# Filler transposes on the tensor engine at start-up and before the expert blocks, with a semaphore that starts the second batch

A Trainium2 kernel in raw Bass, reviewed for correctness before it was run.

## The reference

~~~python
import numpy as np
import jax
import jax.numpy as jnp
def _softmax(x, axis=-1):
    return jax.nn.softmax(x, axis=axis)
def _gelu(x):
    return jax.nn.gelu(x, approximate=True)
def _silu(x):
    return jax.nn.silu(x)
def _sigmoid(x):
    return jax.nn.sigmoid(x)
def _layernorm(x, axis=-1, eps=1e-05):
    m = jnp.mean(x, axis=axis, keepdims=True)
    v = jnp.var(x, axis=axis, keepdims=True)
    return (x - m) / jnp.sqrt(v + eps)
def _scatter_add(tgt, idx, src, axis=0):
    return tgt.at[idx].add(src)
def _segment_sum(src, seg, n):
    return jax.ops.segment_sum(src, seg, n)
kernel_name = 'mk_seq_preln_d1_jaxref_r8_7dae99'
def setup_inputs(seed: int=0):
    np.random.seed(seed)
    _w = jnp.asarray
    def _L0_attn_setup():
        import jax, jax.numpy as jnp
        import numpy as np
        import math
        DIM_EMB = 128
        DIM_QK = 128
        DIM_V = 128
        NORM_FACT = 1.0 / math.sqrt(DIM_EMB)
        key = jax.random.key(seed)
        k0, k1, k2, k3 = jax.random.split(key, 4)
        x = jax.random.normal(k0, (4, 512, DIM_EMB), dtype=jnp.float32)
        s = 1.0 / math.sqrt(DIM_EMB)
        Wq = jax.random.uniform(k1, (DIM_QK, DIM_EMB), jnp.float32, -s, s)
        Wk = jax.random.uniform(k2, (DIM_QK, DIM_EMB), jnp.float32, -s, s)
        Wv = jax.random.uniform(k3, (DIM_V, DIM_EMB), jnp.float32, -s, s)
        return {'x': x, 'Wq': Wq, 'Wk': Wk, 'Wv': Wv}
    _L0_attn_in = _L0_attn_setup()
    def _L0_ffn_setup():
        import jax, jax.numpy as jnp
        import numpy as np
        B, S, D, E = (4, 256, 128, 8)
        H = 2 * D
        key = jax.random.key(seed)
        ks = jax.random.split(key, 7)
        s_d = 1.0 / np.sqrt(D)
        s_h = 1.0 / np.sqrt(H)
        return {'x': jax.random.normal(ks[0], (B, S, D), dtype=jnp.float32), 'w_router': jax.random.normal(ks[1], (D, E), dtype=jnp.float32) * s_d, 'b_router': jnp.zeros((E,), dtype=jnp.float32), 'w1': jax.random.normal(ks[2], (E, D, H), dtype=jnp.float32) * s_d, 'b1': jnp.zeros((E, H), dtype=jnp.float32), 'w2': jax.random.normal(ks[3], (E, H, D), dtype=jnp.float32) * s_h, 'b2': jnp.zeros((E, D), dtype=jnp.float32)}
    _L0_ffn_in = _L0_ffn_setup()
    _d = {'L0_attn_x': _L0_attn_in['x'], 'L0_attn_Wq': _L0_attn_in['Wq'], 'L0_attn_Wk': _L0_attn_in['Wk'], 'L0_attn_Wv': _L0_attn_in['Wv'], 'L0_ffn_w_router': _L0_ffn_in['w_router'], 'L0_ffn_b_router': _L0_ffn_in['b_router'], 'L0_ffn_w1': _L0_ffn_in['w1'], 'L0_ffn_b1': _L0_ffn_in['b1'], 'L0_ffn_w2': _L0_ffn_in['w2'], 'L0_ffn_b2': _L0_ffn_in['b2']}
    _x0 = _d['L0_attn_x']
    _d['L0_attn_x'] = jax.random.normal(jax.random.fold_in(jax.random.key(seed), 1), (4, 1024, 128), dtype=_x0.dtype)
    del _x0
    return _d
def reference(L0_attn_x, L0_attn_Wq, L0_attn_Wk, L0_attn_Wv, L0_ffn_w_router, L0_ffn_b_router, L0_ffn_w1, L0_ffn_b1, L0_ffn_w2, L0_ffn_b2):
    def _L0_attn_ref(x, Wq, Wk, Wv):
        import jax, jax.numpy as jnp
        import numpy as np
        import math
        DIM_EMB = 128
        DIM_QK = 128
        DIM_V = 128
        NORM_FACT = 1.0 / math.sqrt(DIM_EMB)
        q = jnp.einsum('bne,de->bnd', x, Wq)
        k = jnp.einsum('bne,de->bnd', x, Wk)
        v = jnp.einsum('bne,de->bnd', x, Wv)
        logits = jnp.einsum('bnd,bmd->bnm', q, k)
        score = jax.nn.softmax(logits, axis=-1) * NORM_FACT
        att = jnp.einsum('bnm,bmv->bnv', score, v)
        return att
    def _L0_ffn_ref(x, w_router, b_router, w1, b1, w2, b2):
        import jax, jax.numpy as jnp
        import numpy as np
        B, S, D, E = (4, 256, 128, 8)
        H = 2 * D
        scores = jax.nn.softmax(x @ w_router + b_router, axis=2)
        expert_probs = jnp.max(scores, axis=2)
        expert_idx = jnp.argmax(scores, axis=2)
        h = jax.nn.relu(jnp.einsum('bsd,edh->ebsh', x, w1) + b1[:, None, None, :])
        y = jnp.einsum('ebsh,ehd->ebsd', h, w2) + b2[:, None, None, :]
        onehot = jax.nn.one_hot(expert_idx, E, dtype=x.dtype)
        out = jnp.einsum('ebsd,bse->bsd', y, onehot)
        return out * expert_probs[..., None]
    x = L0_attn_x
    x = x + _L0_attn_ref(_layernorm(x, axis=-1), L0_attn_Wq, L0_attn_Wk, L0_attn_Wv)
    x = x + _L0_ffn_ref(_layernorm(x, axis=-1), L0_ffn_w_router, L0_ffn_b_router, L0_ffn_w1, L0_ffn_b1, L0_ffn_w2, L0_ffn_b2)
    return x
_drawn_inputs = setup_inputs
def setup_inputs(seed=0):
    import zlib
    import numpy as np
    out = dict(_drawn_inputs(seed))
    spreads = {'L0_ffn_b_router': (0.0, 0.1), 'L0_ffn_b1': (0.0, 0.305), 'L0_ffn_b2': (0.0, 0.1)}
    factors = {}
    for name, (base, spread) in spreads.items():
        noise = np.random.default_rng([zlib.crc32(name.encode()), seed]).standard_normal(out[name].shape)
        drawn = base * np.exp(spread * noise) if base else spread * noise
        out[name] = jnp.asarray(drawn.astype(out[name].dtype))
    for name, factor in factors.items():
        out[name] = (out[name] * factor).astype(out[name].dtype)
    return out
~~~

## The kernel before

This version passed the check below.

Parts that the change does not touch are left out, as marked.

~~~python
from contextlib import ExitStack
import concourse.bass as bass
from concourse import mybir
F32 = mybir.dt.float32
F32R = mybir.dt.float32r
BF16 = mybir.dt.bfloat16
I32 = mybir.dt.int32
ACT = mybir.ActivationFunctionType
ALU = mybir.AluOpType
AX = mybir.AxisListType
P = 128
EPS = 1e-5
ROUTE_STEPS = 20
def build_layer(nc, x, Wq, Wk, Wv, w_router, b_router, w1, b1, w2, b2, out):
    B, N, D = x.shape
    E, _, H = w1.shape
    T = 4
    G = T * P
    GROUPS = B * N // G
    PER_BATCH = N // G
    KC = N // P
    HC = H // P
    NORM = float(D) ** -0.5
    BLOCKS = (B * N - E) // P + E
    ROW = 2 * D + 4
    C_PROB, C_TOKEN, C_EXPERT = 2 * D, 2 * D + 1, 2 * D + 2
    NO_TOKEN = 1 << 20
    RING = 8
    BLOCKS_PEELED = 2 * RING - 1
    assert (BLOCKS - BLOCKS_PEELED) % RING == 0
    assert D == P and PER_BATCH == 2 and KC == 2 * T
    x_rows = x.rearrange("b n d -> (b n) d")
    x_tiles = x_rows.rearrange("(t p) d -> p t d", p=P)
    out_rows = out.rearrange("b n d -> (b n) d")
    table = nc.dram_tensor("expert_rows", (BLOCKS * P, ROW), F32, kind="Internal").ap()
    table_blocks = table.rearrange("(n p) c -> n p c", p=P)
    with ExitStack() as ctx:
        def sb(name, shape, dt=F32):
            return ctx.enter_context(nc.sbuf_tensor(name, shape, dt))
        def sem(name):
            return ctx.enter_context(nc.semaphore(name))
        x_all = sb("x_all", [P, GROUPS * T, D])
        keysT = sb("keysT", [P, 2, B * N], F32R)
        values = sb("values", [P, KC, D])
        probs = sb("probs", [P, 2 * T * N])
        qT = sb("qT", [P, 2, 2, G], F32R)
        probsT = sb("probsT", [P, 2, G])
        xn = sb("xn", [P, 2, T, D])
        mixedT = sb("mixedT", [P, 2, G])
        pay = sb("pay", [P, 2, T, ROW])
        pay_i = pay[:, :, :, :].bitcast(I32)
        xn2T = sb("xn2T", [P, G])
        w1_sb = sb("w1_sb", [P, E, H])
        w2_sb = sb("w2_sb", [P, E, HC, D])
        b1_rep = sb("b1_rep", [P, E, H])
        b2_rep = sb("b2_rep", [P, E, D])
        wq_sb = sb("wq_sb", [P, D])
        wk_sb = sb("wk_sb", [P, D])
        wv_sb = sb("wv_sb", [P, D])
        wvT = sb("wvT", [P, D])
        m_hl = sb("m_hl", [P, 2, D], F32R)
        wr_sb = sb("wr_sb", [P, E])
        br_rep = sb("br_rep", [P, E])
        ident = sb("ident", [P, P])
        before_f = sb("before_f", [P, P])
        before = sb("before", [P, P], BF16)
        ones = sb("ones", [P, P], BF16)
        descend = sb("descend", [P, E])
        steps128 = sb("steps128", [P, T, E])
# ... lines 70 to 118 left out
        block_y = [carve(D) for _ in range(2)]
        block_out = [carve(D) for _ in range(RING)]
        ps_s = [ctx.enter_context(nc.psum_tensor(f"ps_s{n}", [P, N], F32)) for n in range(2)]
        ps_t = [ctx.enter_context(nc.psum_tensor(f"ps_t{n}", [P, G], F32)) for n in range(2)]
        ps_u = ctx.enter_context(nc.psum_tensor("ps_u", [P, G], F32))
        ps_m = ctx.enter_context(nc.psum_tensor("ps_m", [P, G], F32))
        x_in = [sem(f"x_in{n}") for n in range(3)]
        qk_in = sem("qk_in")
        v_in = sem("v_in")
        router_in = sem("router_in")
        experts_in = sem("experts_in")
        consts = sem("consts")
        half_ready = sem("half_ready")
        passed = sem("passed")
        pads_ready = sem("pads_ready")
        ident_ready = sem("ident_ready")
        m_psum = sem("m_psum")
        m_hi = sem("m_hi")
        m_lo = sem("m_lo")
        wvT_psum = sem("wvT_psum")
        wvT_ready = sem("wvT_ready")
        ln1 = sem("ln1")
        scale1 = sem("scale1")
        xn_ready = sem("xn_ready")
        xT_psum = sem("xT_psum")
        xT_hi = sem("xT_hi")
        xT_lo = sem("xT_lo")
        q_psum = sem("q_psum")
        q_hi = sem("q_hi")
        q_lo = sem("q_lo")
        values_in = [sem(f"values_in{n}") for n in range(2)]
        s_psum = sem("s_psum")
        max_ready = sem("max_ready")
        exp_ready = sem("exp_ready")
        weight_ready = sem("weight_ready")
        pT_psum = sem("pT_psum")
        pT_copied = [sem(f"pT_copied{n}") for n in range(2)]
        mixed = sem("mixed")
        mixedT_ready = sem("mixedT_ready")
        att_psum = sem("att_psum")
        x1_ready = sem("x1_ready")
        ln2 = sem("ln2")
        scale2 = sem("scale2")
        xn2_ready = sem("xn2_ready")
        xn2T_psum = sem("xn2T_psum")
        xn2T_ready = sem("xn2T_ready")
        logit_psum = sem("logit_psum")
        pick = sem("pick")
        exps_ready = sem("exps_ready")
        prob_ready = sem("prob_ready")
        chosen_ready = sem("chosen_ready")
        counts_psum = sem("counts_psum")
        counts_ready = sem("counts_ready")
        numbered = sem("numbered")
        route = sem("route")
        rows_out = [sem(f"rows_out{n}") for n in range(2)]
        experts_known = sem("experts_known")
        b_in = [sem(f"b_in{n}") for n in range(RING)]
        b_x_psum = sem("b_x_psum")
        b_xT = sem("b_xT")
        b_token = sem("b_token")
        b_up = sem("b_up")
        b_hidden = sem("b_hidden")
        b_t_psum = sem("b_t_psum")
        b_relu = sem("b_relu")
        b_down = sem("b_down")
        b_biased = sem("b_biased")
        b_done = sem("b_done")
        b_out = [sem(f"b_out{n}") for n in range(RING)]
        def wait(eng, s, value):
            if not isinstance(value, int) or value > 0:
                eng.wait_ge(s, value)
        def apart(eng):
            eng.sem_inc(passed, 1)
        def parts(s, b):
            found = [2 * b + s + d for d in (0, -1, -2, 2, 1)]
            found = [v if not isinstance(v, int) or 0 <= v < GROUPS else None for v in found]
            return found
        def ps_att(r):
            return ps_s[0] if is_last(r) else ps_m
        def is_first(g):
            return isinstance(g, int) and g == 0
        def is_last(r):
            return isinstance(r, int) and r == GROUPS - 1
        LAST = GROUPS + 2
        LOOP_FROM, LOOP_TO = 1, (GROUPS - 2) // 2
        def pipeline(eng, step):
            for i in range(2 * LOOP_FROM):
                step(i % 2, i // 2)
            with eng.Fori(LOOP_FROM, LOOP_TO) as b:
                for s in range(2):
                    step(s, b)
            for i in range(2 * LOOP_TO, LAST):
                step(i % 2, i // 2)
        LN1_STEPS = 2 * T
        LN2_STEPS = 2 * T
        POSITION_STEP = 16
        PICK_STEPS = 6
        CONSTS = 4 + E + T + 1 + 3 + 1
        ps_in = lambda a: (ps_u, ps_m)[a % 2][:, 0:P]
        ps_up = lambda a: ps_s[a % 2][:, 0:H]
        ps_hidden = lambda a: ps_s[a % 2][:, G:G + H]
        ps_down = lambda a: ps_t[a % 2][:, 0:D]
        def number(a, n):
            return a + RING * n
        def uses(a, n):
            return a // RING + n
        def experts_from(engine, at, count):
            cells = experts_of[0:1, bass.ds(at, count)]
            return nc.values_load_multi_w_load_instructions(
                cells, engines=[engine], min_val=0, max_val=E - 1,
                skip_runtime_bounds_check_because="each is an index among E experts, or a padding row's 0")[1]
        def blocks(eng, step, engine=None):
            def rounds(first, last, n):
                at = max(first - 3, 0)
                known = engine and experts_from(engine, number(at, n), last - at)
                for a in range(first, last):
                    step(a, n, known and [known[max(a - d, 0) - at] for d in (3, 2, 1, 0)])
            rounds(0, RING, 0)
            rounds(RING, BLOCKS_PEELED, 0)
            with eng.Fori(0, (BLOCKS - BLOCKS_PEELED) // RING) as n:
                rounds(BLOCKS_PEELED, BLOCKS_PEELED + RING, n)
        block = ctx.enter_context(nc.Block())
        @block.sync
        def _(sp):
            sp.dma_start(x_all[:, 0:T, :], x_tiles[:, 0:T, :]).then_inc(x_in[0], 16)
            sp.dma_start(wq_sb[:, :], Wq).then_inc(qk_in, 16)
            sp.dma_start(wk_sb[:, :], Wk).then_inc(qk_in, 16)
            sp.dma_start(x_all[:, T:2 * T, :], x_tiles[:, T:2 * T, :]).then_inc(x_in[1], 16)
            sp.dma_start(wv_sb[:, :], Wv).then_inc(v_in, 16)
            sp.dma_start(wr_sb[:, :], w_router).then_inc(router_in, 16)
            sp.dma_start(br_rep[:, :], b_router.partition_broadcast(P)).then_inc(router_in, 16)
            sp.dma_start(x_all[:, 2 * T:, :], x_tiles[:, 2 * T:, :]).then_inc(x_in[2], 16)
            def load_values(b):
                for h in range(2):
                    sp.wait_ge(xn_ready, T * (2 * b + h + 1))
                    apart(sp)
                    wait(sp, mixed, KC * (2 * b - 1) + T * h + T)
                    apart(sp)
                    sp.dma_start(values[:, T * h:T * h + T, :], xn[:, h, :, :]).then_inc(values_in[h], 16)
            load_values(0)
            sp.dma_start(w1_sb[:, :, :], w1.rearrange("e d h -> d e h")).then_inc(experts_in, 16)
            for c in range(HC):
                sp.dma_start(w2_sb[:, :, c, :], w2[:, c * P:(c + 1) * P, :].rearrange("e p d -> p e d"))\
                  .then_inc(experts_in, 16)
            sp.dma_start(b1_rep[:, :, :], b1.partition_broadcast(P)).then_inc(experts_in, 16)
            sp.dma_start(b2_rep[:, :, :], b2.partition_broadcast(P)).then_inc(experts_in, 16)
            with sp.Fori(1, B) as b:
                load_values(b)
            for n in range(2):
                sp.wait_ge(rows_out[n], 16 + 16 * T * GROUPS // 2)
            sp.wait_ge(pT_psum, KC * GROUPS)
            first_rows = table_blocks[:, 0, C_EXPERT:C_EXPERT + 1].rearrange("n c -> c n")
            sp.dma_start(experts_of[0:1, :], first_rows.bitcast(I32),
                         allow_slow_non_contiguous=True).then_inc(experts_known, 16)
            def load_block(a, n, _):
                free = number(a, n) + 1 - RING
                wait(sp, b_done, free)
                apart(sp)
                wait(sp, b_token, free)
                apart(sp)
                rows = table_blocks[bass.ds(number(a, n), 1), :, :].rearrange("n p c -> p (n c)")
                sp.dma_start(block_in[a % RING], rows).then_inc(b_in[a % RING], 16)
            blocks(sp, load_block)
            for n in range(RING):
                sp.wait_ge(b_out[n], 16 * len(range(n, BLOCKS, RING)))
        @block.gpsimd
        def _(pool):
            pool.memset(ident[:, :], 0.0).then_inc(ident_ready, 1)
            pool.wait_ge(ident_ready, 1)
            pool.affine_select(out=ident[:, :], in_=ident[:, :], compare_op=ALU.not_equal, fill=1.0,
                               base=0, pattern=[[-1, P]], channel_multiplier=1).then_inc(ident_ready, 1)
            pool.memset(minus_half[:, :], -0.5).then_inc(half_ready, 1)
            pool.wait_ge(half_ready, 1)
            def rsqrt(mv, rstd, shift, step):
                count, base = step
                pool.tensor_scalar(rstd[:, :], mv[:, :, 1], EPS, None, ALU.add).then_inc(count, 1)
                pool.wait_ge(count, base + 1)
                pool.tensor_tensor(rstd[:, :], rstd[:, :], minus_half[:, :], ALU.pow).then_inc(count, 1)
                pool.wait_ge(count, base + 2)
                pool.tensor_tensor(shift[:, :], mv[:, :, 0], rstd[:, :], ALU.mult).then_inc(count, 1)
                pool.wait_ge(count, base + 3)
                apart(pool)
                pool.tensor_scalar(shift[:, :], shift[:, :], -1.0, None, ALU.mult).then_inc(count, 1)
            def scale_rows(k):
                pool.wait_ge(ln1, LN1_STEPS * k + LN1_STEPS)
                wait(pool, xn_ready, T * k)
                apart(pool)
                rsqrt(mv1, rstd1, shift1, (scale1, 4 * k))
            def scale_x1(r):
                pool.wait_ge(ln2, LN2_STEPS * r + LN2_STEPS)
                wait(pool, xn2_ready, T * r)
                apart(pool)
                rsqrt(mv2, rstd2, shift2, (scale2, 4 * r))
            for k in range(2):
                scale_rows(k)
            pool.memset(pad_rows[:, :], 0.0).then_inc(pads_ready, 1)
            pool.wait_ge(pads_ready, 1)
            pool.memset(pad_rows[:, C_TOKEN:C_TOKEN + 1].bitcast(I32), NO_TOKEN).then_inc(pads_ready, 1)
            pool.wait_ge(pads_ready, 2)
            table_columns = table.rearrange("(n p) c -> p n c", p=P)
            for n, (lo, hi) in enumerate(((0, BLOCKS // 2), (BLOCKS // 2, BLOCKS))):
                pool.dma_start(table_columns[:, lo:hi, :],
                             pad_rows[:, :].unsqueeze(1).to_broadcast([P, hi - lo, ROW])).then_inc(rows_out[n], 16)
            pool.memset(before_f[:, :], 1.0).then_inc(consts, 1)
            pool.wait_ge(consts, 1)
            pool.affine_select(out=before_f[:, :], in_=before_f[:, :], compare_op=ALU.is_gt, fill=0.0,
                               base=0, pattern=[[1, P]], channel_multiplier=-1).then_inc(consts, 1)
            pool.wait_ge(consts, 2)
            pool.tensor_copy(before[:, :], before_f[:, :]).then_inc(consts, 1)
            pool.memset(ones[:, :], 1.0).then_inc(consts, 1)
            for e in range(E):
                pool.memset(descend[:, e:e + 1], float(E - e)).then_inc(consts, 1)
            for j in range(T):
                pool.memset(steps128[:, j, :], float(P * j)).then_inc(consts, 1)
            pool.iota(tokens[:, :], pattern=[[P, GROUPS * T]], base=0, channel_multiplier=1).then_inc(consts, 1)
            for state in (cap, nxt, scan):
                pool.memset(state[:], 0.0).then_inc(consts, 1)
            pool.memset(pay[:, :, :, ROW - 1:ROW], 0.0).then_inc(consts, 1)
            pool.wait_ge(consts, CONSTS)
            def number_rows(r, s, b):
                wait(pool, rows_out[s], 16 + (b - 1) * 16 * T)
                apart(pool)
                pool.tensor_copy(pay_i[:, s, :, C_TOKEN], tokens[:, bass.ds(r * T, T)]).then_inc(numbered, 1)
                pool.wait_ge(pick, PICK_STEPS * r + 5)
                apart(pool)
                pool.tensor_scalar(pay_i[:, s, :, C_EXPERT], best_key[:, :], -1.0, float(E),
                                   ALU.mult, ALU.add).then_inc(numbered, 1)
            def scatter_rows(r, s):
                pool.wait_ge(route, ROUTE_STEPS * r + POSITION_STEP)
                apart(pool)
                pool.wait_ge(numbered, 2 * r + 2)
                pool.wait_ge(xn2_ready, T * r + T)
                pool.wait_ge(x1_ready, T * r + T)
                pool.wait_ge(prob_ready, 2 * r + 2)
                apart(pool)
                for j in range(T):
                    pool.indirect_dma_start(
                        out=table[:, :], out_offset=bass.IndirectOffsetOnAxis(ap=position[:, s, j:j + 1], axis=0),
                        in_=pay[:, s, j, :], in_offset=None,
                        bounds_check=BLOCKS * P - 1, oob_is_err=False).then_inc(rows_out[s], 16)
            def step(s, b):
                g, p, r, k, u = parts(s, b)
                if r is not None:
                    scale_x1(r)
                if k is not None:
                    scale_rows(k)
                if r is not None:
                    if is_last(r):
                        scatter_rows(r - 1, 1 - s)
                    number_rows(r, s, b)
                    if g is not None or p is None:
                        scatter_rows(r, s)
                elif s == 1:
                    for n in range(2):
                        pool.wait_ge(rows_out[n], 16)
            pipeline(pool, step)
            def scatter_block(a, n, _):
                pool.wait_ge(b_done, number(a, n) + 1)
                apart(pool)
                pool.wait_ge(b_token, number(a, n) + 1)
                apart(pool)
                pool.indirect_dma_start(
                    out=out_rows, in_=block_out[a % RING], in_offset=None,
                    out_offset=bass.IndirectOffsetOnAxis(
                        ap=block_token[a % RING], axis=0),
                    bounds_check=B * N - 1, oob_is_err=False).then_inc(b_out[a % RING], 16)
            blocks(pool, scatter_block)
        @block.vector
        def _(dve):
            tt = dve.tensor_tensor
            def stats(src, bn, mv, count, base, part):
                if part in (0, None):
                    for j in range(T):
                        dve.bn_stats(out=bn[:, j, :], in_=src(j)).then_inc(count, 1)
                if part in (1, None):
                    for j in range(T):
                        dve.wait_ge(count, base + j + 1)
                        apart(dve)
                        dve.bn_aggr(out=mv[:, j, :], in_=bn[:, j, :]).then_inc(count, 1)
            def stats1_of(k, s, part=None):
                if part in (0, None):
                    if isinstance(k, int) and k < 2:
                        dve.wait_ge(x_in[k], 16)
                    else:
                        dve.wait_ge(x_in[2], 16)
                    wait(dve, scale1, 4 * k)
                stats(lambda j: x_all[:, bass.ds(k * T + j, 1), :].rearrange("p a d -> p (a d)"),
                      stats1, mv1, ln1, LN1_STEPS * k, part)
            def xT_lo_of(k, ps=ps_m):
                dve.wait_ge(xT_hi, k + 1)
                cols = bass.ds(k * G, G)
                tt(keysT[:, 1, cols], ps[:, :], keysT[:, 0, cols].bitcast(F32), ALU.subtract).then_inc(xT_lo, 1)
            def q_lo_of(k, s):
                dve.wait_ge(q_hi, k + 1)
                tt(qT[:, s, 1, :], ps_m[:, :], qT[:, s, 0, :].bitcast(F32), ALU.subtract).then_inc(q_lo, 1)
            stats1_of(0, 0)
# ... lines 416 to 421 left out
            def step(s, b):
                g, p, r, k, u = parts(s, b)
                q = 1 - s
                def row_max(j):
# ... lines 426 to 428 left out
                    wait(dve, exp_ready, T * (g - 2) + j + 1)
                    dve.tensor_reduce(out=neg_max[:, s, j:j + 1], in_=ps_s[j % 2][:, :], axis=AX.X,
                                      op=ALU.max, negate=True).then_inc(max_ready, 1)
                def evacuate(c):
# ... lines 433 to 557 left out
                if r is not None:
                    stats2_of(0)
                    stats2_of(1)
                if is_last(r):
                    for part in range(2):
                        place_rows(r - 1, q, part)
# ... lines 564 to 573 left out
                if r is not None:
                    probability()
                place_now = r is not None and not (g is None and p is not None)
                if place_now:
                    place_rows(r, s, 0)
# ... lines 579 to 611 left out
        def _(act):
# ... lines 613 to 634 left out
            def step(s, b):
                g, p, r, k, u = parts(s, b)
                q = 1 - s
                def exponentials(j):
# ... lines 639 to 641 left out
                    if j == 0:
                        wait(act, pT_psum, KC * (g - 2) + KC)
                        wait(act, weight_ready, 2 * (g - 2) + 2)
                    act.activation(probs_tile(s, j), ps_s[j % 2][:, :], ACT.Exp, bias=neg_max[:, s, j:j + 1],
                                   accum_out=row_sum[:, s, j:j + 1]).then_inc(exp_ready, 1)
                def evacuate(c):
# ... lines 648 to 658 left out
                def mixed_out(v, parity):
                    act.wait_ge(mixed, KC * v + KC)
                    wait(act, att_psum, v)
                    act.copy(mixedT[:, parity, :], ps_u[:, :]).then_inc(mixedT_ready, 1)
                if r is not None and not is_last(r):
                    mixed_out(r, s)
                if is_first(g):
# ... lines 666 to 697 left out
                exponentials(2)
                if k is not None:
                    norm1(k, s, b + 1)
                if g is not None:
                    evacuate(7)
                if r is not None:
                    act.wait_ge(pick, PICK_STEPS * r + 3)
                    wait(act, prob_ready, 2 * r)
                    act.activation(exps[:, :, :], below[:, :, :], ACT.Exp).then_inc(exps_ready, 1)
                    act.wait_ge(counts_psum, r + 1)
                    wait(act, route, ROUTE_STEPS * r)
                    act.copy(counts[:, :, :], ps_m[:, 0:(T + 1) * E].rearrange("p (t e) -> p t e", e=E))\
                       .then_inc(counts_ready, 1)
                exponentials(3)
                if k is not None:
                    xT_hi_of(k)
            pipeline(act, step)
            def transposed(a, n):
                t = number(a, n)
                act.wait_ge(b_x_psum, t + 1)
                wait(act, b_up, t - 1)
                act.copy(block_T[a % 2], ps_in(a)).then_inc(b_xT, 1)
            def tokens_of(a, n):
                act.wait_ge(b_in[a % RING], 16 * (uses(a, n) + 1))
                wait(act, b_out[a % RING], 16 * uses(a, n))
                apart(act)
                act.copy(block_token[a % RING], block_in[a % RING][:, C_TOKEN:C_TOKEN + 1].bitcast(I32))\
                   .then_inc(b_token, 1)
            def relu(a, n):
                t = number(a, n)
                act.wait_ge(b_t_psum, t + 1)
                wait(act, b_down, t - 1)
                act.activation(hiddenT[a % 2], ps_hidden(a), ACT.Relu).then_inc(b_relu, 1)
            def block_step(a, n, _):
                transposed(a, n)
                if a > 1:
                    relu(a - 2, n)
                tokens_of(a, n)
            blocks(act, block_step)
            for a in (BLOCKS - 2, BLOCKS - 1):
                relu(a, 0)
        @block.tensor
        def _(pe):
            HI_LO = ((0, 0), (0, 1), (1, 0))
            def transpose_rows(k, s, ps=ps_m):
                pe.wait_ge(xn_ready, T * k + T)
                for j in range(T):
                    last = pe.transpose(ps[:, j * P:(j + 1) * P], xn[:, s, j, :], ident[:, :])
                last.then_inc(xT_psum, 1)
            def queries(k):
                pe.wait_ge(xT_lo, k + 1)
                for n, (wh, xh) in enumerate(HI_LO):
                    last = pe.matmul(ps_m[:, :], m_hl[:, wh, :], keysT[:, xh, bass.ds(k * G, G)],
                                     start=(n == 0), stop=(n == 2))
                last.then_inc(q_psum, 1)
            pe.wait_ge(qk_in, 32)
            pe.matmul(ps_t[0][:, 0:D], wq_sb[:, :], wk_sb[:, :], start=True, stop=True).then_inc(m_psum, 1)
            pe.wait_ge(ident_ready, 2)
            pe.wait_ge(v_in, 16)
            pe.transpose(ps_t[1][:, 0:D], wv_sb[:, :], ident[:, :]).then_inc(wvT_psum, 1)
            transpose_rows(0, 0)
            pe.wait_ge(m_lo, 1)
            queries(0)
            transpose_rows(1, 1, ps_u)
            def step(s, b):
                g, p, r, k, u = parts(s, b)
                q = 1 - s
                def logits(j):
                    if g is None:
                        return
                    if j == 0:
                        pe.wait_ge(q_lo, g + 1)
                        pe.wait_ge(xT_lo, PER_BATCH * (b + 1))
                    wait(pe, exp_ready, T * g + j - 1)
                    for n, (qh, kh) in enumerate(HI_LO):
                        for h in range(N // G):
                            last = pe.matmul(ps_s[j % 2][:, h * G:(h + 1) * G], qT[:, s, qh, j * P:(j + 1) * P],
                                             keysT[:, kh, bass.ds(b * N + h * G, G)],
                                             start=(n == 0), stop=(n == 2))
                    last.then_inc(s_psum, 1)
                def transposes(c):
                    if p is None:
                        return
                    if c == 0:
                        pe.wait_ge(exp_ready, T * p + T)
                    wait(pe, pT_copied[c % 2], T * p + c // 2)
                    for j in range(T):
                        last = pe.transpose(ps_t[c % 2][:, j * P:(j + 1) * P],
                                            probs_tile(q, j)[:, c * P:(c + 1) * P], ident[:, :])
                    last.then_inc(pT_psum, 1)
                def mix(c):
                    if p is None:
                        return
                    if c % T == 0:
                        pe.wait_ge(values_in[c // T], 16 * (b + 1 - q))
                    if c == 0:
                        wait(pe, mixedT_ready, p)
                    pe.wait_ge(pT_copied[c % 2], T * p + c // 2 + 1)
                    pe.matmul(ps_u[:, :], values[:, c, :], probsT[:, c % 2, :],
                              start=(c == 0), stop=(c == KC - 1)).then_inc(mixed, 1)
                def attend(v, parity):
                    pe.wait_ge(mixedT_ready, v + 1)
                    if is_last(v):
                        pe.wait_ge(exp_ready, T * GROUPS)
                    else:
                        wait(pe, counts_ready, v)
                        pe.wait_ge(xT_lo, k if k is not None else GROUPS)
                    for j in range(T):
                        last = pe.matmul(ps_att(v)[:, j * D:(j + 1) * D],
                                         mixedT[:, parity, j * P:(j + 1) * P], wvT[:, :],
                                         start=True, stop=True)
                    last.then_inc(att_psum, 1)
                def transpose_xn2():
                    pe.wait_ge(xn2_ready, T * r + T)
                    pe.wait_ge(x1_ready, T * r + T)
                    if is_last(r):
                        pe.wait_ge(counts_ready, r)
                    pe.wait_ge(q_lo, GROUPS if u is None else u + 1)
                    for j in range(T):
                        last = pe.transpose(ps_m[:, j * P:(j + 1) * P], pay[:, s, j, 0:D], ident[:, :])
                    last.then_inc(xn2T_psum, 1)
                def router():
# ... lines 820 to 823 left out
                    last.then_inc(logit_psum, 1)
                def count():
                    pe.wait_ge(pick, PICK_STEPS * r + 1)
                    pe.wait_ge(chosen_ready, r + 1)
                    for j in range(T + 1):
                        out_j = ps_m[:, j * E:(j + 1) * E]
                        for i in range(min(j, T)):
                            last = pe.matmul(out_j, ones[:, :], chosen_b[:, i, :], start=(i == 0),
                                             stop=(j == T and i == T - 1))
                        if j < T:
                            last = pe.matmul(out_j, before[:, :], chosen_b[:, j, :], start=(j == 0), stop=True)
# ... lines 835 to 850 left out
                mix(0)
                if r is not None and not is_last(r):
                    attend(r, s)
                transposes(2)
# ... lines 855 to 866 left out
                mix(4)
                if g is None and p is not None:
                    transposes(6)
                    mix(5)
                    transposes(7)
                    mix(6)
                    mix(7)
                    transpose_xn2()
                    attend(p, q)
                    router()
                    count()
                    return
                if r is not None:
                    transpose_xn2()
                transposes(6)
                mix(5)
                if r is not None:
                    router()
                logits(3)
                transposes(7)
                if r is not None:
                    count()
                mix(6)
                if k is not None:
                    if r is not None:
                        pe.wait_ge(counts_ready, r + 1)
                    pe.wait_ge(q_lo, u + 1)
                    transpose_rows(k, s)
                mix(7)
            pipeline(pe, step)
            pe.wait_ge(experts_in, 16 * (3 + HC))
            pe.wait_ge(counts_ready, GROUPS)
            def transpose_block(a, n):
                pe.wait_ge(b_in[a % RING], 16 * (uses(a, n) + 1))
                wait(pe, b_xT, number(a, n) - 1)
                pe.transpose(ps_in(a), block_in[a % RING][:, 0:D], ident[:, :]).then_inc(b_x_psum, 1)
            def up(a, n, expert):
                t = number(a, n)
                pe.wait_ge(b_xT, t + 1)
                wait(pe, b_hidden, t - 1)
                pe.matmul(ps_up(a), block_T[a % 2], w1_sb[:, bass.ds(expert, 1), :].rearrange("p a h -> p (a h)"),
                          start=True, stop=True).then_inc(b_up, 1)
            def transpose_hidden(a, n):
                t = number(a, n)
                pe.wait_ge(b_hidden, t + 1)
                wait(pe, b_relu, t - 1)
                for c in range(HC):
                    last = pe.transpose(ps_hidden(a)[:, c * P:(c + 1) * P], hidden[a % 2][:, c * P:(c + 1) * P],
                                        ident[:, :])
                last.then_inc(b_t_psum, 1)
            def down(a, n, expert):
                t = number(a, n)
                pe.wait_ge(b_relu, t + 1)
                wait(pe, b_biased, t - 1)
                for c in range(HC):
                    last = pe.matmul(ps_down(a), hiddenT[a % 2][:, c * P:(c + 1) * P],
                                     w2_sb[:, bass.ds(expert, 1), c, :].rearrange("p a d -> p (a d)"),
                                     start=(c == 0), stop=(c == HC - 1))
                last.then_inc(b_down, 1)
            pe.wait_ge(experts_known, 16)
            def block_step(a, n, experts):
                transpose_block(a, n)
                if a > 1:
                    transpose_hidden(a - 2, n)
                if a > 2:
                    down(a - 3, n, experts[0])
                up(a, n, experts[3])
            blocks(pe, block_step, mybir.EngineType.PE)
            last = BLOCKS - 1
            experts = experts_from(mybir.EngineType.PE, last - 2, 3)
            transpose_hidden(last - 1, 0)
            down(last - 2, 0, experts[0])
            transpose_hidden(last, 0)
            down(last - 1, 0, experts[1])
            down(last, 0, experts[2])
_INS = ['L0_attn_x', 'L0_attn_Wq', 'L0_attn_Wk', 'L0_attn_Wv', 'L0_ffn_w_router', 'L0_ffn_b_router',
        'L0_ffn_w1', 'L0_ffn_b1', 'L0_ffn_w2', 'L0_ffn_b2']
def kernel(**inputs):
    import numpy as _np
    import concourse.bacc as _bacc
    from concourse import mybir as _mybir
    from concourse.bass_utils import run_bass_kernel_spmd as _run
    nc = _bacc.Bacc("TRN2", target_bir_lowering=False, num_devices=1)
    arrays, args = {}, []
    for name in _INS:
        a = _np.ascontiguousarray(inputs[name])
        arrays[f"in_{name}"] = a
        args.append(nc.dram_tensor(f"in_{name}", a.shape, _mybir.dt.from_np(a.dtype), kind="ExternalInput").ap())
    shape = inputs['L0_attn_x'].shape
    out = nc.dram_tensor("out", shape, _mybir.dt.from_np(_np.dtype("float32")), kind="ExternalOutput").ap()
    build_layer(nc, *args, out)
    r = _run(nc, [arrays], core_ids=[0])
    return r.results[0]["out"]
~~~

## The change

The tensor engine's clock drops when it sits idle, and this kernel leaves it idle twice: while the first rows, weights and layer norm are prepared, and while the routed rows are scattered and the expert table is read back. The change fills those gaps with identity transposes written to a part of `ps_s[1]` that holds nothing live at those moments. A new semaphore, `last_scatters`, is raised by the Pool engine inside the last group's scatter, so that the final batch runs close to the first expert block. The wait on the identity matrix moves to the front because the filler needs it first; the computed values stay the same.

~~~diff
--- before.py
+++ after.py
@@ -10,8 +10,9 @@
 AX = mybir.AxisListType
 P = 128
 EPS = 1e-5
 ROUTE_STEPS = 20
+WARM_START, WARM_NORM, WARM_SPLIT, WARM_TABLE = 14, 24, 14, 22
 def build_layer(nc, x, Wq, Wk, Wv, w_router, b_router, w1, b1, w2, b2, out):
     B, N, D = x.shape
     E, _, H = w1.shape
     T = 4
@@ -170,8 +171,9 @@
         counts_psum = sem("counts_psum")
         counts_ready = sem("counts_ready")
         numbered = sem("numbered")
         route = sem("route")
+        last_scatters = sem("last_scatters")
         rows_out = [sem(f"rows_out{n}") for n in range(2)]
         experts_known = sem("experts_known")
         b_in = [sem(f"b_in{n}") for n in range(RING)]
         b_x_psum = sem("b_x_psum")
@@ -237,8 +239,9 @@
             rounds(0, RING, 0)
             rounds(RING, BLOCKS_PEELED, 0)
             with eng.Fori(0, (BLOCKS - BLOCKS_PEELED) // RING) as n:
                 rounds(BLOCKS_PEELED, BLOCKS_PEELED + RING, n)
+        WARM_AT = H
         block = ctx.enter_context(nc.Block())
         @block.sync
         def _(sp):
             sp.dma_start(x_all[:, 0:T, :], x_tiles[:, 0:T, :]).then_inc(x_in[0], 16)
@@ -356,8 +359,10 @@
                     pool.indirect_dma_start(
                         out=table[:, :], out_offset=bass.IndirectOffsetOnAxis(ap=position[:, s, j:j + 1], axis=0),
                         in_=pay[:, s, j, :], in_offset=None,
                         bounds_check=BLOCKS * P - 1, oob_is_err=False).then_inc(rows_out[s], 16)
+                    if is_last(r) and j == 0:
+                        pool.sem_inc(last_scatters, 1)
             def step(s, b):
                 g, p, r, k, u = parts(s, b)
                 if r is not None:
                     scale_x1(r)
@@ -749,17 +754,24 @@
                 for n, (wh, xh) in enumerate(HI_LO):
                     last = pe.matmul(ps_m[:, :], m_hl[:, wh, :], keysT[:, xh, bass.ds(k * G, G)],
                                      start=(n == 0), stop=(n == 2))
                 last.then_inc(q_psum, 1)
+            def keep_warm(count):
+                for _ in range(count):
+                    pe.transpose(ps_s[1][:, WARM_AT:WARM_AT + P], ident[:, :], ident[:, :])
+            pe.wait_ge(ident_ready, 2)
+            keep_warm(WARM_START)
             pe.wait_ge(qk_in, 32)
             pe.matmul(ps_t[0][:, 0:D], wq_sb[:, :], wk_sb[:, :], start=True, stop=True).then_inc(m_psum, 1)
-            pe.wait_ge(ident_ready, 2)
             pe.wait_ge(v_in, 16)
             pe.transpose(ps_t[1][:, 0:D], wv_sb[:, :], ident[:, :]).then_inc(wvT_psum, 1)
+            keep_warm(WARM_NORM)
             transpose_rows(0, 0)
+            keep_warm(WARM_SPLIT)
             pe.wait_ge(m_lo, 1)
             queries(0)
             transpose_rows(1, 1, ps_u)
+            keep_warm(WARM_SPLIT)
             def step(s, b):
                 g, p, r, k, u = parts(s, b)
                 q = 1 - s
                 def logits(j):
@@ -922,8 +934,10 @@
                     last = pe.matmul(ps_down(a), hiddenT[a % 2][:, c * P:(c + 1) * P],
                                      w2_sb[:, bass.ds(expert, 1), c, :].rearrange("p a d -> p (a d)"),
                                      start=(c == 0), stop=(c == HC - 1))
                 last.then_inc(b_down, 1)
+            pe.wait_ge(last_scatters, 1)
+            keep_warm(WARM_TABLE)
             pe.wait_ge(experts_known, 16)
             def block_step(a, n, experts):
                 transpose_block(a, n)
                 if a > 1:
~~~

## The check

The check is the build for the chip, then a run in the instruction-level simulator with its race detector on. The run must end, and the outputs must be finite and agree with the reference within bounds. The ways it can end:

A. it passes
B. a data race: two accesses to the same memory (SBUF, PSUM or DRAM) that nothing orders, a PSUM bank conflict among them
C. a semaphore race: a wait that different increments can meet, or an increment or clear that is not ordered with a wait and can change what the wait sees
D. deadlock or hang: instructions wait on each other for ever, whether the build finds the cycle, the simulator stops, or the run times out
E. NaN or inf turns up in an output or on the way
F. wrong values: finite, but they differ from the reference by more than the check allows
G. a read of memory that was never written or still holds another tile's data, or an access out of bounds
H. the build refuses the kernel: no space, an operand or instruction that the hardware rules do not allow, or a check of the builder such as low-precision accumulation
I. the chip stops the program with an error

## The review, before the run

**Scratch region.** `ps_s` tensors are `[P, N]` F32 with N = 1024, which is two PSUM banks each. `WARM_AT = H` is 256, so `keep_warm` writes columns 256 to 383, inside the first bank of `ps_s[1]`. The shape is 128 by 128 with F32 in and out, the same form as the existing transposes. No shown code reads these columns as filler.

**Start-up, against the first logits.** The startup code shown uses `ps_t[0]`, `ps_t[1]`, `ps_m` and `ps_u`, not `ps_s[1]`. Its first real writer is `logits(1)` of group 0, on the same engine and later in program order. DVE and ACT read it only behind `s_psum`, which that logits matmul raises. The Trainium skill's PSUM page says matmuls complete in program order, and the old kernel already relies on this where only `last` carries the increment. The filler is therefore ordered before every reader.

**Before the blocks, against the last softmax.** This is the place that deserves the least trust. Group 7's `logits(3)` lands in `ps_s[1]` and is read by DVE's `row_max` and ACT's `exponentials(3)`.
- At i = 8, `transposes(0)` waits for `exp_ready` at T*7+4 = 32.
- `attend(7)` repeats that with `pe.wait_ge(exp_ready, T * GROUPS)`.
- ACT's exponential takes `neg_max` from DVE, so the DVE read precedes it.

Both reads are finished before PE reaches the last batch. The last group's attention output goes to `ps_s[0]`. Counting uses `ps_m`, and PE has also passed `pe.wait_ge(counts_ready, GROUPS)`.

**After the last batch.** `ps_up(1)` is columns 0:256 of the same bank and `ps_hidden(1)` is in the second bank. Both are written later by PE, and their readers wait on `b_up` and `b_t_psum`. No other engine touches the bank while the filler runs.

**Accumulation bits.** A transpose clears written-bits over its bank. No group is open in `ps_s[1]` at any of the five calls. Each later group there begins with `start=True`, from `logits` (n == 0) or from `up`. The groups in `ps_m`, `ps_u` and `ps_t` are in other banks.

**`ident`.** Pool's memset and affine_select bring `ident_ready` to 2, and the moved `pe.wait_ge(ident_ready, 2)` precedes every use. Pool does these first and waits for nothing from PE, so the move adds no cycle. Nothing shown writes `ident` afterwards.

**`last_scatters` count.** `is_last(r)` is true only for the Python integer 7.
- Inside `scatter_rows`, `r` is the parameter, so the deferred call `scatter_rows(r - 1, 1 - s)` sees 6 and does not increment.
- At i = 9, g and p are None and r = 7, so `if g is not None or p is None` admits `scatter_rows(7, 1)`.
- The `j == 0` test then gives exactly one increment, against one wait for 1. No other increment can meet that wait.

**Deadlock.** Pool's last scatter needs `route`, `numbered`, `xn2_ready`, `x1_ready` and `prob_ready`. These come from DVE, ACT and Pool, fed by PE work that ends with `count()` at i = 9, before the new wait. For group 7, `number_rows` needs `rows_out[1]` at 16 + 3*64 = 208. The initial fill plus groups 1, 3 and 5 supply exactly that. SP's path to `experts_known` needs `rows_out` and `pT_psum`, not the filler.

**Early signal.** `pool.sem_inc` may fire before the scatter lands. That is harmless, because the filler reads only `ident`. Expert indices stay behind `pe.wait_ge(experts_known, 16)` and rows behind `b_in`.

**Build.** `sem_inc` is already used on Pool through `apart`. Three consecutive PE waits are no more than `transpose_xn2` has. The count is about 83 semaphores of the 256 on the core, of which some are reserved. 88 extra transposes cost little.

**Numerics.** No computed operand changes. The filler yields zeros and ones that are never read.

The remaining doubt is the omitted code: an unseen reader of `ps_s[1]` at start-up or in the last step.

A 94%, B 2%, C 1%, D 1%, E 0%, F 1%, G 0%, H 1%, I 0%.

Forecast: A

## The result

The version passed the check.

## An earlier try

An earlier version of this change failed with a semaphore race:

~~~text
SemaphoreRace: PE (I-4420) waits for semaphore $154 rows_out1 >= 240, which can be met by Pool (I-711) (incremented it to 224), Pool (I-714) (incremented it to 240) and also by Pool (I-717) (incremented it to 256), Pool (I-720) (incremented it to 272): on hardware the wait may pass after either.
~~~

From that version to this one:

~~~diff
--- before.py
+++ after.py
@@ -166,18 +166,19 @@
         logit_psum = sem("logit_psum")
         pick = sem("pick")
         exps_ready = sem("exps_ready")
         prob_ready = sem("prob_ready")
         chosen_ready = sem("chosen_ready")
         counts_psum = sem("counts_psum")
         counts_ready = sem("counts_ready")
         numbered = sem("numbered")
         route = sem("route")
+        last_scatters = sem("last_scatters")
         rows_out = [sem(f"rows_out{n}") for n in range(2)]
         experts_known = sem("experts_known")
         b_in = [sem(f"b_in{n}") for n in range(RING)]
         b_x_psum = sem("b_x_psum")
         b_xT = sem("b_xT")
         b_token = sem("b_token")
         b_up = sem("b_up")
         b_hidden = sem("b_hidden")
         b_t_psum = sem("b_t_psum")
@@ -353,18 +354,20 @@
                 pool.wait_ge(xn2_ready, T * r + T)
                 pool.wait_ge(x1_ready, T * r + T)
                 pool.wait_ge(prob_ready, 2 * r + 2)
                 apart(pool)
                 for j in range(T):
                     pool.indirect_dma_start(
                         out=table[:, :], out_offset=bass.IndirectOffsetOnAxis(ap=position[:, s, j:j + 1], axis=0),
                         in_=pay[:, s, j, :], in_offset=None,
                         bounds_check=BLOCKS * P - 1, oob_is_err=False).then_inc(rows_out[s], 16)
+                    if is_last(r) and j == 0:
+                        pool.sem_inc(last_scatters, 1)
             def step(s, b):
                 g, p, r, k, u = parts(s, b)
                 if r is not None:
                     scale_x1(r)
                 if k is not None:
                     scale_rows(k)
                 if r is not None:
                     if is_last(r):
                         scatter_rows(r - 1, 1 - s)
@@ -926,19 +929,19 @@
             def down(a, n, expert):
                 t = number(a, n)
                 pe.wait_ge(b_relu, t + 1)
                 wait(pe, b_biased, t - 1)
                 for c in range(HC):
                     last = pe.matmul(ps_down(a), hiddenT[a % 2][:, c * P:(c + 1) * P],
                                      w2_sb[:, bass.ds(expert, 1), c, :].rearrange("p a d -> p (a d)"),
                                      start=(c == 0), stop=(c == HC - 1))
                 last.then_inc(b_down, 1)
-            pe.wait_ge(rows_out[1], 16 + 16 * T * GROUPS // 2 - 32)
+            pe.wait_ge(last_scatters, 1)
             keep_warm(WARM_TABLE)
             pe.wait_ge(experts_known, 16)
             def block_step(a, n, experts):
                 transpose_block(a, n)
                 if a > 1:
                     transpose_hidden(a - 2, n)
                 if a > 2:
                     down(a - 3, n, experts[0])
                 up(a, n, experts[3])
~~~

## Which parts matter

Each of these was run through the same check:

- the change without its part at lines 360 to 360 (from `def step(s, b):`) of the kernel before: deadlocked ("DeadlockException: Deadlock detected! / simulate(): machine quiescent with 41 timeline(s) still parked — deadlock: /   core 0 I-137: parked on SemWait { wait: SyncWait { sync_type: semaphore, id: 174, ant_name: Some("b_done"), wait_mode: sem_ge_imm, wait_value: Some(1), wait_reg: None }, receive_overhead_ns: 0 }")

## Why

**The signal for the last batch.** The earlier try decides this place. It waited on `rows_out[1]` for `16 + 16 * T * GROUPS // 2 - 32`. With T = 4 and GROUPS = 8 that is 16 + 256 - 32 = 240.

Before the last group's scatters, `rows_out[1]` stands at 208: 16 from the padding fill and 64 each from groups 1, 3 and 5. `number_rows` waits for that value first, through `wait(pool, rows_out[s], 16 + (b - 1) * 16 * T)` with b = 4. The four scatters of group 7 then take it to 224, 240, 256 and 272. Pool issues them in a loop with no wait between them, so 240 is a value in the middle of four DMAs in flight. The tool says this directly: the wait "can be met by" the increments to 224 and 240 and "also by" those to 256 and 272.

The full count does not have this trouble. SP waits for `16 + 16 * T * GROUPS // 2`, which is 272, and only all four scatters together reach that.

The passing version gives the signal its own semaphore. `if is_last(r) and j == 0:` guards `pool.sem_inc(last_scatters, 1)`. Inside `scatter_rows` the name `r` is the parameter, so the deferred call `scatter_rows(r - 1, 1 - s)` passes 6 and raises nothing. Group 7 is scattered once, in the step with i = 9, outside the loop. One increment meets one wait for 1.

**The increment is needed.** With it left out, the simulator ended in a deadlock. In code order, the Pool increment would sit in the last `scatter_rows`, before Pool's `blocks(pool, scatter_block)`. PE's `pe.wait_ge(last_scatters, 1)` sits before `blocks(pe, block_step, mybir.EngineType.PE)`. With no increment PE never transposes the first block, so no block finishes. The printed line is a wait for `b_done` of 1. SP's `load_block` and Pool's `scatter_block` both have such a wait, and the message does not say which one it is.

Moving the increment behind Pool's block loop should also deadlock, because `scatter_block` waits for `b_done` first (not run).

**What the early signal protects.** The increment follows the issue of a scatter, not its landing. That suffices because `keep_warm` reads only `ident` and writes only `ps_s[1]`. The expert indices remain behind `pe.wait_ge(experts_known, 16)`, and the rows behind `b_in`.

**The scratch bank.** `WARM_AT` is 256, so the filler writes columns 256 to 383 of `ps_s[1]`, in its first 2 KiB bank.
- At start-up the first real writer is `logits(1)` of group 0, later on the same engine. That group raises `s_psum` when it is done; the waits of its readers lie in lines that are left out.
- Before the last batch, PE has passed `pe.wait_ge(exp_ready, T * GROUPS)` in `attend`. ACT's exponentials therefore have read `ps_s[1]`, and the row maxima that feed them come earlier.
- The groups that follow start with `start=(n == 0)` or `start=True`, so written-bits that the filler leaves do not enter a sum.

A `keep_warm` call between the matmuls of a logits group on `ps_s[1]` would write into that group's live columns 256 to 383 and may clear its written-bits (not run).

**The identity.** `pe.wait_ge(ident_ready, 2)` moved up, ahead of the first filler. Pool raises it to 2 without waiting for PE. Had the wait stayed after `m_psum`, the first filler would read `ident` while Pool may still be writing it (not run).

**Not settled.** The runs do not test the filler calls one by one. Nothing shown measures whether the change is faster. Some DVE and ACT lines are left out, so their reads of `ps_s[1]` are followed only through the semaphores that are visible.

## On a chip

The pass says nothing about whether the filler keeps the clock up: the Trainium skill's page "TensorE: Matmul & The Clock Gate" says that transpose-mode work does not count as busy in the same way and that the full-rate state does not engage for it, so the aim of the change needs a timed run. The values do not depend on that, which rests on the code: in the lines shown the filler's columns are read only as logits, and each logits group overwrites them first.

## The review in hindsight

The forecast was right. The step that decided it is the count: "gives exactly one increment, against one wait for 1. No other increment can meet that wait." The earlier try failed on just this property, with a wait for 240 in the middle of four scatters.

The check that `r` is the parameter inside `scatter_rows` was also worth making, because it closes the deferred call for group 6. The "Early signal" paragraph rightly separated a signal used only for timing from one that guards data.

The bank argument was carried by a quoted wait, `pe.wait_ge(exp_ready, T * GROUPS)`, together with the dependence of the exponentials on `neg_max`.

No real flaw touches the outcome. The review did not ask whether transposes serve as warming work, which is a question of speed that this check does not ask either.

## What to carry to other kernels

When a wait is added on a semaphore that several DMAs in flight raise, write out the values it passes through. A threshold between the first and the last of them can be met by different increments, and the detector refused it here even though the wait guarded no data. Wait for the full count if the wait guards what the DMAs move. If it serves only timing, as here, the event can have its own semaphore with one increment; count that increment over every call, because leaving it out deadlocked the kernel. For filler work written to a shared PSUM bank, find the last reader before it and the wait that orders that reader ahead of it, check that no accumulation group is open in the bank and no other engine touches it meanwhile, and check that the next group there starts afresh.
